# A change to a kernel

A Trainium2 kernel in raw Bass for eight cores. Each change is traced through the code before it is run; then its result is given, and at the end why.

## The inputs

The reference program's inputs, by name, type and shape, before any split over the cores:

~~~text
L0_attn_x: float32 [8, 512, 256]
L0_attn_norm_w: float32 [256]
L0_attn_norm_b: float32 [256]
L0_attn_in_w: float32 [256, 1024]
L0_attn_in_b: float32 [1024]
L0_attn_conv_w: float32 [512, 4]
L0_attn_conv_b: float32 [512]
L0_attn_bc_w: float32 [512, 32]
L0_attn_bc_b: float32 [32]
L0_attn_dtr_w: float32 [512, 16]
L0_attn_dtr_b: float32 [16]
L0_attn_dt_w: float32 [16, 512]
L0_attn_dt_b: float32 [512]
L0_attn_out_w: float32 [512, 256]
L0_attn_out_b: float32 [256]
L0_ffn_wqkv: float32 [2, 256, 1536]
L0_ffn_q_scale: float32 [2, 64]
L0_ffn_k_scale: float32 [2, 64]
L0_ffn_wo: float32 [2, 512, 256]
L0_ffn_ln_g: float32 [2, 256]
L0_ffn_ln_b: float32 [2, 256]
L0_ffn_w1: float32 [2, 256, 1364]
L0_ffn_b1: float32 [2, 1364]
L0_ffn_w2: float32 [2, 682, 256]
L0_ffn_b2: float32 [2, 256]
L1_attn_Wq: float32 [256, 1024]
L1_attn_Wk: float32 [256, 1024]
L1_attn_Wv: float32 [256, 1024]
L1_attn_Wf: float32 [256, 1024]
L1_attn_Wb: float32 [256, 16]
L1_attn_A_log: float32 [16]
L1_attn_dt_bias: float32 [1024]
L1_attn_Wg: float32 [256, 1024]
L1_attn_bg: float32 [1024]
L1_attn_Wo: float32 [1024, 256]
L1_attn_norm_w: float32 [64]
L1_ffn_W1: float32 [1024, 256]
L1_ffn_W2: float32 [256, 1024]
L1_ffn_ln_g: float32 [256]
L1_ffn_ln_b: float32 [256]
L1_ffn_router_W: float32 [128, 256]
L1_ffn_router_b: float32 [128]
L1_ffn_raw_U: float32 [128, 256]
L1_ffn_raw_V: float32 [128, 256]
L1_ffn_gamma: float32 [1, 1, 256]
~~~

## The kernel

This version passes the check below. Parts that the changes do not touch are left out, as marked.

~~~python
from contextlib import ExitStack
import numpy as np
import concourse.bass as bass
from concourse import mybir
F32 = mybir.dt.float32
BF16 = mybir.dt.bfloat16
ACT = mybir.ActivationFunctionType
ALU = mybir.AluOpType
AX = mybir.AxisListType.X
P = 128
CORES = 8
B, L, H = 1, 512, 256
NT = L // P
HC = H // P
LN_EPS = 1e-5
INNER, NS, CONV, DTR = 512, 16, 4, 16
IC = INNER // P
DEPTH, NH, DH, WIN = 2, 8, 64, 128
FI = NH * DH
FC = FI // P
HID = int(H * 4 * 2 / 3)
UC = -(-HID // P)
LAST = HID - (UC - 1) * P
QK_SCALE = 8.0
LH, LD = 16, 64
KD = LH * LD
KC = KD // P
# ... lines 28 to 30 left out
    half = np.arange(0, DH, 2, dtype=np.float32)
# ... lines 32 to 37 left out
    scale = base[None, :] ** power[:, None]
    scale = np.concatenate([scale, scale], -1)
# ... lines 40 to 46 left out
    after = (i[None, :] > i[:, None]).astype(np.float32)
# ... lines 48 to 59 left out
class Banks:
    def __init__(self, products, banks, filled, emptied):
        self.banks, self.filled_sem, self.emptied_sem = banks, filled, emptied
        self.place, self.by, self.nth, count = {}, [], [], {}
        for i, (key, engine) in enumerate(products):
            assert key not in self.place, key
            self.place[key] = i
            count[engine] = count.get(engine, 0) + 1
            self.by.append(engine)
            self.nth.append(count[engine])
    def bank(self, key):
        return self.banks[self.place[key] % len(self.banks)]
    def claim(self, pe, key):
        before = self.place[key] - len(self.banks)
        if before >= 0:
            pe.wait_ge(self.emptied_sem[self.by[before]], self.nth[before])
        return self.bank(key)
    def filled(self, eng, key):
        eng.wait_ge(self.filled_sem, self.place[key] + 1)
        return self.bank(key)
    def emptied(self, eng, key):
        i = self.place[key]
        eng.wait_ge(self.emptied_sem[self.by[i]], self.nth[i])
class Memory:
    ALIGN = 32
    def __init__(self, nc):
        self.nc, self.next = nc, -(-nc.sbuf_base // self.ALIGN) * self.ALIGN
        self.home, self.free = {}, {}
    def size(self, shape, dt):
        return -(-int(np.prod(shape[1:])) * mybir.dt.size(dt) // self.ALIGN) * self.ALIGN
    def place(self, name, shape, dt, at):
# ... lines 91 to 98 left out
    def over(self, homes, name, shape, dt=F32):
        for before, after in zip(homes, homes[1:]):
            assert self.home[before][1] == self.home[after][0], homes
        at = self.free.get(homes[0], self.home[homes[0]][0])
        self.free[homes[0]] = at + self.size(shape, dt)
        assert self.free[homes[0]] <= self.home[homes[-1]][1], (name, homes)
        return self.place(name, shape, dt, at)
class Tensors:
    pass
class Chain:
    def __init__(self, eng, sem):
        self.eng, self.sem, self.count = eng, sem, 0
    def __call__(self, instruction):
        self.count += 1
        instruction.then_inc(self.sem, 1)
        self.eng.wait_ge(self.sem, self.count)
def split3(ap, n):
    return ap.rearrange("p (a b) -> p a b", a=n)
def spread(column, shape):
# ... lines 118 to 132 stand in the diff
    out = [(("hT", 0, t), "act") for t in range(NT)]
    out += [(("q", 0, 0), "dve"), (("k", 0, 0), "dve"), (("v", 0, 0), "act")]
    for l in range(DEPTH):
# ... lines 136 to 151 left out
        else:
            out += [(("down", l, t), "dve") for t in range(NT)]
    return out
def ssm_products():
    out = [(("zT", c), "act") for c in range(HC)]
    out += [(("xb", f), "act") for f in range(IC)] + [(("z", f), "act") for f in range(IC)]
# ... lines 158 to 164 stand in the diff
        return mem.new("one_" + name, shape, dt)
    def sem(name):
        return ctx.enter_context(nc.semaphore("one_" + name))
# ... lines 168 to 172 left out
    wo = [sb(f"wo{l}", [P, FC, H]) for l in range(DEPTH)]
# ... lines 174 to 191 left out
    xs = sb("xs", [P, NT, H])
# ... lines 193 to 199 left out
    zs = sm[:, 0:2, :, :].rearrange("p i h k -> p (i h) k")
# ... lines 201 to 211 left out
    mv = sb("mv", [P, NT, 2])
    var = sb("var", [P, NT])
    rstd = sb("rstd", [P, NT])
# ... lines 215 to 220 left out
    xa = sb("xa", [P, IC, L])
    dt = sb("dt", [P, IC, L])
    bcr = sb("bcr", [NS, 3, L])
    rounded = bcr[:, 2, :].bitcast(BF16).rearrange("p (i t) -> p i t", i=2)
    left = scratch[0:NS]
# ... lines 226 to 234 stand in the diff
    later = stage_two_state(nc, ctx, mem, w, consts)
    memset_done = sem("memset_done")
    masks_ready = sem("masks_ready")
    rope_ready = sem("rope_ready")
# ... lines 239 to 245 stand in the diff
    x_again = sem("x_again")
    x_added = sem("x_added")
    dve_chain = sem("dve_chain")
    pool_chain = sem("pool_chain")
    var_ready = sem("var_ready")
    rstd_ready = sem("rstd_ready")
    xn_ready = sem("xn_ready")
    zn_ready = sem("zn_ready")
    opening = {name: sem("opening_" + name) for name in ("var", "rstd", "xn", "zn")}
# ... lines 255 to 261 left out
    n_ready = sem("n_ready")
    conv_ready = sem("conv_ready")
    xa_ready = sem("xa_ready")
    pre_ready = sem("pre_ready")
# ... lines 266 to 272 stand in the diff
    hc_ready = sem("hc_ready")
    y_added = sem("y_added")
# ... lines 275 to 295 left out
        for part in range(2):
# ... lines 297 to 315 left out
    loads["ssm_out"] = [(out_w[:], wide(w["L0_attn_out_w"])), (w2[1][LAST + 1:LAST + 2, UC - 1], w["L0_attn_out_b"].unsqueeze(0))]
    ORDER = ("x", "ident", "qkv0", "rope", "window", "ssm_in", "conv", "wo0", "ssm_rates", "ffn0", "qkv1", "wo1", "ffn1",
             "ssm_out")
    assert set(ORDER) == set(loads)
    loaded = {group: sem("loaded_" + group) for group in ORDER}
# ... lines 321 to 326 stand in the diff
    @block.sync
    def _(sp):
        with nc.allow_non_contiguous_dma(reason="per-feature vectors as columns, once"):
            for group in ORDER:
                for dst, src in loads[group]:
                    sp.dma_start(dst, src).then_inc(loaded[group], 16)
            sp.wait_ge(memset_done, 1)
            for l in range(DEPTH):
                for t in range(NT):
                    FB.emptied(sp, ("wo", l, t))
                    sp.dma_start(xs[:, t, 0:P], xf[:, t, 0:P]).then_inc(shifted[l][t], 16)
# ... lines 338 to 343 stand in the diff
                        load_next(sp, "queries")
                        FB.filled(sp, ("down", 0, NT - 1))
                        load_next(sp, "hidden")
                        load_next(sp, "setup")
# ... lines 348 to 354 left out
            sp.dma_start(xs[:], x_rows[0]).then_inc(x_again, 16)
# ... lines 356 to 358 left out
    def _(pe):
        def mm(out, lhsT, rhs, first, last):
            return pe.matmul(out, lhsT, rhs, start=first, stop=last)
        def close(product, banks):
            product.then_inc(banks.filled_sem, 1)
# ... lines 364 to 368 left out
        def ssm_inputs():
            pe.wait_ge(opening["zn"], NT)
# ... lines 371 to 389 left out
        def ssm_rates():
            MB.emptied(pe, ("BCR",))
            for c in range(IC):
                bank = MB.claim(pe, ("dt", c))
                close(mm(bank, dt_w[:, c * P:(c + 1) * P], bcr[:, 2, :], True, True), MB)
        def ssm_mean():
            bank = MB.claim(pe, ("mean",))
            pe.wait_ge(dt_ready, IC)
# ... lines 398 to 413 stand in the diff
            else:
                pe.wait_ge(opening["xn"], t + 1)
            rows = xf if l else xs
            turn(FB, ("hT", l, t), lambda c: rows[:, t, c * P:(c + 1) * P], HC)
# ... lines 418 to 433 left out
        def scores(l, t):
# ... lines 435 to 439 left out
            for p in range(0, PAIRS, 2):
# ... lines 441 to 445 left out
                for h in range(2):
                    for k in range(0 if t else 1, 2):
                        for i in range(2):
                            head = score_heads(p + i)[h]
                            rows = slice(i * DH, (i + 1) * DH)
# ... lines 451 to 469 left out
        def attend(l, t):
# ... lines 471 to 474 left out
            for h in range(NH):
                rows = slice(h % 2 * DH, (h % 2 + 1) * DH)
# ... lines 477 to 489 left out
        def ffn_in(l, t):
            pe.wait_ge(n_ready, l * NT + t + 1)
# ... lines 492 to 527 left out
        ssm_inputs()
        for l in range(DEPTH):
# ... lines 530 to 536 stand in the diff
                if t + 1 < NT:
                    project(l, t + 1, "qkv")
                if (l, t) == (0, 0):
# ... lines 540 to 557 stand in the diff
            ffn_in(l, NT - 1)
# ... lines 559 to 580 stand in the diff
                for t in range(NT):
                    ssm_out(t)
    @block.scalar
    def _(act):
        def run(out, src, func, **kw):
            return nc.scalar.activation(out, src, func, **kw)
        def free(instruction, banks):
            instruction.then_inc(banks.emptied_sem["act"], 1)
        def ssm_inputs():
            loads_done(act, "ssm_in")
            for c in range(HC):
                free(run(zT[:, c, :], MB.filled(act, ("zT", c)), ACT.Identity,
                         scale=cols["norm_w"][:, c:c + 1], bias=cols["norm_b"][:, c:c + 1]), MB)
# ... lines 594 to 596 left out
        def conv_silus():
            for f in range(IC):
                act.wait_ge(conv_ready, (CONV - 1) * IC + f + 1)
                run(xa[:, f, :], y[:, f, :], ACT.Silu).then_inc(xa_ready, 1)
# ... lines 601 to 611 left out
        def rate_exps():
            for c in range(IC):
                MB.emptied(act, ("dt", c))
                run(dt[:, c, :], dt[:, c, :], ACT.Exp).then_inc(e_ready, 1)
        def rate_logs():
# ... lines 617 to 641 stand in the diff
        def square(l, t, i):
            g = l * NT + t
# ... lines 644 to 648 left out
            run(sq, bank, ACT.Square).then_inc(sq_ready, 1)
# ... lines 650 to 654 left out
        def attention(l, t):
            g = l * NT + t
            lo = 0 if t else P
            def exps(p):
# ... lines 659 to 662 left out
                for h in range(2):
                    last = run(sm[:, p, h, lo:2 * P], bank[:, h, lo:], ACT.Exp, bias=nmax[:, p, h:h + 1],
                               accum_out=rsum[:, p, h:h + 1])
                free(last, FB)
            def take(p):
                src = FB.filled(act, ("pT", l, t, p)).rearrange("p (h k q) -> p h k q", h=2, k=2)
# ... lines 669 to 684 stand in the diff
            if t + 1 < NT:
                square(l, t + 1, 1)
            take(2)
# ... lines 688 to 702 stand in the diff
            if (l, t) == (0, 1):
# ... lines 704 to 706 left out
        def widen_sums(g):
            act.wait_ge(rinv_ready, g + 1)
            for a in range(2):
                pairs = rsum[:, 2 * a:2 * a + 2, :].rearrange("p b i -> p i b")
                dst = rwide[:, 2 * a * P:2 * (a + 1) * P].rearrange("p (i b d) -> p i b d", i=2, b=2)
                last = run(dst, pairs.unsqueeze(3).to_broadcast([P, 2, 2, DH]), ACT.Copy)
            last.then_inc(rwide_ready, 1)
        def stage_two_norms():
            later.loads_done(act, "queries", "setup")
            run(later.squares, later.ubasis[:], ACT.Square, accum_out=later.unit[:, 0:1]).then_inc(later.prep["squares"], 1)
            act.wait_ge(later.prep["squares"], 1)
            run(later.squares, later.vbasis[:], ACT.Square, accum_out=later.unit[:, 1:2]).then_inc(later.prep["squares"], 1)
            run(later.rate[:], later.rate[:], ACT.Exp).then_inc(later.prep["rate_exp"], 1)
        def stage_two_decays():
# ... lines 721 to 727 left out
            run(later.decay_all[:], rate[:, LH:], ACT.Exp, scale=float(P)).then_inc(later.prep["decays"], 1)
        def ffn_features(l, t):
            if t == 0:
                loads_done(act, f"ffn{l}")
            src = FB.filled(act, ("nT", l, t))
            for c in range(HC):
                at = l * HC + c
                last = run(hT_write[:, c, t * P:(t + 1) * P], src[:, c * P:(c + 1) * P], ACT.Identity,
                           scale=cols["ln_g"][:, at:at + 1], bias=cols["ln_b"][:, at:at + 1])
            free(last, FB)
        def ffn_gates(l):
# ... lines 739 to 752 stand in the diff
        square(0, 0, 0)
# ... lines 754 to 757 left out
        for l in range(DEPTH):
            for t in range(NT):
# ... lines 760 to 806 stand in the diff
                    if k == 0:
                        loads_done(dve, "conv")
                        MB.emptied(dve, ("xb", f))
                        ins = nc.vector.tensor_scalar(y[:, f, :], xb[:, f, 0:L], conv_w[:, f, 0:1],
                                                      cols["conv_b"][:, f:f + 1], ALU.mult, ALU.add)
                    else:
                        dve.wait_ge(conv_ready, (k - 1) * IC + f + 1)
                        ins = nc.vector.scalar_tensor_tensor(
                            out=y[:, f, :], in0=xb[:, f, k:k + L], scalar=conv_w[:, f, k:k + 1],
                            in1=y[:, f, :], op0=ALU.mult, op1=ALU.add)
                    ins.then_inc(conv_ready, 1)
        def rate_inputs():
            loads_done(dve, "ssm_rates")
            for c in range(IC):
                nc.vector.tensor_scalar(dt[:, c, :], MB.filled(dve, ("dt", c)), cols["dt_b"][:, c:c + 1],
                                        20.0, ALU.add, ALU.min).then_inc(MB.emptied_sem["dve"], 1)
# ... lines 823 to 827 left out
        def split_rows():
# ... lines 829 to 860 stand in the diff
                bank = FB.filled(dve, (name, l, t))
# ... lines 862 to 867 left out
                rows = qk[:, i, :].rearrange("p (h d) -> p h d", h=NH)
                dve.wait_ge(sq_ready, 2 * g + i + 1)
                tt(rows, heads, cos, ALU.mult)
                tt(turned.rearrange("p (h s d) -> p h s d", h=NH, s=2), swapped, sin, ALU.mult)\
                    .then_inc(FB.emptied_sem["dve"], 1)
# ... lines 873 to 876 left out
        def normalize(l, t):
            g = l * NT + t
            for i in range(2):
                rows = qk[:, i, :].rearrange("p (h d) -> p h d", h=NH)
                dve.wait_ge(rnorm_ready, 2 * g + i + 1)
                tt(rows, rows, spread(rnorm[:, i, :], [P, NH, DH]), ALU.mult).then_inc(qk_ready, 1)
        def attention(l, t):
            g = l * NT + t
            lo = 0 if t else P
            for p in range(PAIRS):
# ... lines 887 to 894 stand in the diff
                clip_rates()
# ... lines 896 to 899 left out
            if (l, t) == (0, 1):
# ... lines 901 to 922 stand in the diff
                stage_two_rates()
        def normalize_out(l, t):
            src = split3(FB.filled(dve, ("oT", l, t)), FC)
            FB.emptied(dve, ("rb", l, t))
            tt(oT[:], src, rbs[:], ALU.mult).then_inc(FB.emptied_sem["dve"], 1)
# ... lines 928 to 935 left out
        def stage_two_biases():
# ... lines 937 to 939 left out
            nc.vector.tensor_scalar(later.dtb[:], later.dtb[:], -1.0, None, ALU.mult).then_inc(later.prep["biases"], 1)
        def add_rows(key, t):
            if key == ("wo", 0, 0):
# ... lines 943 to 952 stand in the diff
            if f == 0:
                loads_done(dve, f"ffn{l}")
            bank = FB.filled(dve, ("up", l, f))
            FB.emptied(dve, ("gate", l, f))
            nc.vector.scalar_tensor_tensor(
                out=u[0:m, f, :], in0=bank[0:m, :], scalar=cols["b1"][0:m, at:at + 1],
                in1=gl[0:m, f % 2, :], op0=ALU.add, op1=ALU.mult).then_inc(FB.emptied_sem["dve"], 1)
# ... lines 960 to 963 left out
        for part in range(2):
            dve.memset(bcr_w[:, :, 32 * part + NS:32 * (part + 1)], 0.0)
        dve.memset(hid[32:64, (UC - 1) * L:UC * L], 1.0)
        dve.memset(one[:], 1.0)
        dve.memset(mean_w[:], 1.0 / INNER).then_inc(memset_done, 1)
        prepare = Chain(dve, setup_chain)
# ... lines 970 to 982 stand in the diff
            for i in range(2):
                s = scales[:, i, l, :]
                flip = split3(s, 2)[:, ::-1, :]
                tt(rope[:, l, 2 * i], table[:, 2 * i], s.unsqueeze(1).to_broadcast([P, NT, DH]), ALU.mult)
# ... lines 987 to 994 left out
        for l in range(DEPTH):
            for t in range(NT):
# ... lines 997 to 1020 stand in the diff
                stage_two_biases()
    @block.gpsimd
    def _(pool):
        norms, tiles = [0], [0]
        def inverse_roots(first=0, last=NT):
            norms[0] += 1
            pool.wait_ge(var_ready, norms[0])
            nc.gpsimd.tensor_tensor(rstd[:, first:last], var[:, first:last], neghalf[:, first:last], ALU.pow)\
                .then_inc(rstd_ready, 1)
        def inverse_norms(g):
            for i in range(2):
                pool.wait_ge(ssq_ready, 2 * g + i + 1)
                nc.gpsimd.tensor_scalar(ssq[:, i, :], ssq[:, i, :], 1e-24, None, ALU.max)\
                    .then_inc(pool_chain, 1)
                pool.wait_ge(pool_chain, 2 * g + i + 1)
# ... lines 1036 to 1069 stand in the diff
            nc.gpsimd.tensor_tensor(rstd[:], var[:], neghalf[:, 0:NT], ALU.pow).then_inc(opening["rstd"], 1)
        inverse_norms(0)
# ... lines 1072 to 1103 stand in the diff
        pool.wait_ge(later.prep["unit_max"], 1)
        nc.gpsimd.tensor_tensor(later.unit[:, 0:2], later.unit[:, 2:4], later.neghalf[:, 0:2], ALU.pow)\
            .then_inc(later.prep["unit_roots"], 1)
    def add_last(dve, t):
        key = ("down", DEPTH - 1, t)
        nc.vector.tensor_tensor(xf[:, t, :], xf[:, t, :], FB.filled(dve, key)[:, 0:H], ALU.add)\
            .then_inc(FB.emptied_sem["dve"], 1)
        FB.emptied(dve, key)
    before = Tensors()
    before.ident, before.xf, before.add_last = ident, xf, add_last
# ... lines 1114 to 1145 left out
def stage_two_state(nc, ctx, mem, w, consts):
    s = Tensors()
    def over(homes, *tensors):
        homes = [home if home in mem.home else "one_" + home for home in homes]
        return [mem.over(homes, "two_" + name, *form) for name, *form in tensors]
    def sem(name):
        return ctx.enter_context(nc.semaphore("two_" + name))
# ... lines 1153 to 1169 left out
    s.wo, = over(["vv", "qT"], ("wo", [P, KC, H]))
    s.w2t, s.beta, s.top, s.mass, s.kn, s.stat, s.mv, s.var, s.rstd = over(
        ["w1_1"], ("w2t", [P, FFC, H]), ("beta", [P, NT, LH]), ("top", [P, NT, TOPK]),
        ("mass", [P, 4, NT]), ("kn", [P, NT, LH]), ("stat", [P, NT, 6]), ("mv", [P, NT, 2]), ("var", [P, NT]),
        ("rstd", [P, NT]))
    s.xn, = over(["xs"], ("xn", [P, NT, H]))
    s.zn, = over(["hT"], ("zn", [P, NT, H]))
# ... lines 1177 to 1183 stand in the diff
    s.gate0, s.r = over(["w2_1", "out_w"], ("gate0", [P, KC // 2, L]), ("r", [P, NT, NB]))
    s.gate1, = over(["two_wk"], ("gate1", [P, KC // 2, L]))
    s.g0, = over(["two_wq"], ("g0", [P, KC // 2, L]))
    s.g1, = over(["bcr", "bc3"], ("g1", [P, KC // 2, L]))
# ... lines 1188 to 1213 left out
    for half in range(2):
        part = slice(half * LD, (half + 1) * LD)
# ... lines 1216 to 1219 left out
    s.prep = {step: sem("prep_" + step) for step in ("squares", "rate_exp", "rates", "unit_max", "unit_roots", "decays",
                                                     "decays_masked", "biases", "basis", "wo")}
    def loads_done(eng, *groups):
        for group in groups:
            eng.wait_ge(s.loaded[group], 16 * len(s.loads[group]))
# ... lines 1225 to 1229 left out
def stage_two(nc, ctx, block, ps, before, s, result):
    ident, xi = before.ident, before.xf
    wq, wk, wf, wg, wb, wo, w1t, w2t, router = s.wq, s.wk, s.wf, s.wg, s.wb, s.wo, s.w1t, s.w2t, s.router
# ... lines 1233 to 1235 left out
    xn, zn, xT, nT, qT, big, beta, r = s.xn, s.zn, s.xT, s.nT, s.qT, s.big, s.beta, s.r
    top, mass, k, v, vt, sqs, kn, kT, qd, sm = s.top, s.mass, s.k, s.v, s.vt, s.sqs, s.kn, s.kT, s.qd, s.sm
    og, ogg, osq, state, oT, stat, mv, var, rstd = s.og, s.ogg, s.osq, s.state, s.oT, s.stat, s.mv, s.var, s.rstd
# ... lines 1239 to 1244 left out
    QSLOTS = KC // 2
    def sem(name):
        return ctx.enter_context(nc.semaphore("two_" + name))
    BK = Banks(mixer_products(), [ps[:, (FFN_BANKS + i) % 8, :] for i in range(8)], sem("filled"),
# ... lines 1249 to 1251 left out
    var_ready = sem("var_ready")
    rstd_ready = sem("rstd_ready")
# ... lines 1254 to 1286 left out
        def mm(out, lhsT, rhs, first, last):
            return pe.matmul(out, lhsT, rhs, start=first, stop=last)
        def close(product):
            product.then_inc(BK.filled_sem, 1)
# ... lines 1291 to 1453 left out
        def run(out, src, func, **kw):
            return nc.scalar.activation(out, src, func, **kw)
# ... lines 1456 to 1498 left out
        run(alpha, alpha, ACT.Ln, bias=one[:]).then_inc(alpha_ready, 1)
# ... lines 1500 to 1525 left out
        chain = Chain(dve, dve_chain)
        def tt(out, a, b, op):
            return nc.vector.tensor_tensor(out, a, b, op)
        def by_head(ap):
            return ap.rearrange("p (h d) -> p h d", d=LD)
        def norm(src, dst, tiles, count, signal):
            cut = slice(tiles[0], tiles[-1] + 1)
            for t in tiles:
                last = nc.vector.bn_stats(stat[:, t, :], src[:, t, :])
            chain(last)
            for t in tiles:
                last = nc.vector.bn_aggr(mv[:, t, :], stat[:, t, :])
            chain(last)
            nc.vector.tensor_scalar(var[:, cut], mv[:, cut, 1], LN_EPS, None, ALU.add).then_inc(var_ready, 1)
            dve.wait_ge(rstd_ready, count)
            for t in tiles:
                nc.vector.tensor_scalar(dst[:, t, :], src[:, t, :], mv[:, t, 0:1], rstd[:, t:t + 1],
                                        ALU.subtract, ALU.mult).then_inc(signal, 1)
# ... lines 1544 to 1615 left out
        nc.vector.tensor_scalar(wo[:], wo[:], col[:, 2 * HC:2 * HC + 1], None, ALU.mult).then_inc(s.prep["wo"], 1)
# ... lines 1617 to 1631 left out
        chain(nc.vector.scalar_tensor_tensor(out=kn[:], in0=kn[:], scalar=256.0, in1=beta[:],
                                             op0=ALU.mult, op1=ALU.mult))
# ... lines 1634 to 1658 left out
        def tt(out, a, b, op):
            return nc.gpsimd.tensor_tensor(out, a, b, op)
        def by_head(ap):
            return ap.rearrange("p (h d) -> p h d", d=LD)
        def inverse_roots(tiles, count):
            cut = slice(tiles[0], tiles[-1] + 1)
            pool.wait_ge(var_ready, count)
            tt(rstd[:, cut], var[:, cut], neghalf[:, cut], ALU.pow).then_inc(rstd_ready, 1)
# ... lines 1667 to 1703 left out
        ps = ctx.enter_context(nc.psum_tensor("ps", [P, 8, 512], F32))
        block = ctx.enter_context(nc.Block())
        first, later = stage_one(nc, ctx, block, ps, mem, aps, aps["shape_constants"])
        stage_two(nc, ctx, block, ps, first, later, result)
def kernel(**inputs):
# ... lines 1709 to 1712 left out
    def given(name, value):
        a = np.ascontiguousarray(value)
        arrays[f"in_{name}"] = a
        aps[name] = nc.dram_tensor(f"in_{name}", a.shape, mybir.dt.from_np(a.dtype), kind="ExternalInput").ap()
# ... lines 1717 to 1730 left out
~~~

## The check

Each version is built for the chip and then run in the instruction-level simulator with its race detector on. The run must end, and the outputs must be finite and agree with the reference within bounds. A version can fail by a data race, a semaphore race, a deadlock, NaN or inf, wrong values, a read of memory that it has not written, or a refusal by the build. The simulator fills memory that was never written with NaN and refuses most reads of bytes that still belong to an earlier tile.

## Change 1, to the kernel above

~~~diff
--- before.py
+++ after.py
@@ -118,15 +118,17 @@
     return column.unsqueeze(2).to_broadcast(shape)
 ATT = [(l, t) for l in range(DEPTH) for t in range(NT)]
 PAIRS = FC
-FFN_BANKS = 5
+FFN_BANKS = 4
+DECAY_BANK = 6
 POOL_GATES = 2
-EARLY = 2
-STEPS = [(n, c) for n in range(NS) for c in range(IC)]
-FFN_ROWS = (3, 2)
-PLACES = [(0, NT - 1, 0), (0, NT - 1, 1)] + [("ffn", 0, i) for i in range(FFN_ROWS[0])] + ["layer"] \
-    + [(1, t, i) for t in range(NT) for i in range(2)] + [("ffn", 1, i) for i in range(FFN_ROWS[1])]
-ROW_AT = {place: n for n, place in enumerate(PLACES)}
-assert len(PLACES) == NS
+EARLY = 1
+POINTS = [(0, NT - 1, p) for p in "ABCD"] + [("ffn", 0, p) for p in ("norm", 0, 1, 2, 3, 4, 5, "down", "next")] \
+    + [("layer", 0), ("layer", 1)] + [(1, t, p) for t in range(NT - 1) for p in "BCD"] \
+    + [(1, NT - 1, p) for p in "BC"] + [("ffn", 1, p) for p in ("norm", 0, 1, 2, 3, 4)]
+HALF_AT = {point: j for j, point in enumerate(POINTS)}
+HALVES = 2 * NS
+SLOTS = 4
+assert len(POINTS) == HALVES
 def score_heads(p):
     return [4 * (p // 2) + 2 * i + p % 2 for i in range(2)]
 def block_products():
@@ -158,7 +160,7 @@
     out += [(("BCR",), "act")]
     out += [(("dt", c), "dve") for c in range(IC)] + [(("mean",), "dve")]
     for n in range(NS):
-        out += [(("Brow", n), "act"), (("Crow", n), "dve")]
+        out += [(("Crow", n), "dve")]
     return out
 def stage_one(nc, ctx, block, ps, mem, w, consts):
     def sb(name, shape, dt=F32):
@@ -226,9 +228,9 @@
     bc3 = sb("bc3", [64 + NS, 2, L], BF16)
     pick3 = sb("pick3", [64 + NS, NS], BF16)
     brow = sb("brow", [P, 2, L])
-    decay = sb("decay", [P, 4, L])
-    zT = decay[:, 0:HC, :]
-    st = sb("st", [P, 4, L])
+    st = sb("st", [P, 2 * SLOTS, L])
+    zT = st[:, 0:HC, :]
+    decay = ps[:, DECAY_BANK:DECAY_BANK + 2, :]
     bcr_w = sb("bcr_w", [P, IC, 64 + DTR])
     dt_w = sb("dt_w", [DTR, INNER])
     rbs = sb("rbs", [P, FC, P])
@@ -239,7 +241,7 @@
     setup_chain = sem("setup_chain")
     FB = Banks(block_products(), [ps[:, i, :] for i in range(FFN_BANKS)], sem("blk_filled"),
                {"act": sem("blk_act_emptied"), "dve": sem("blk_dve_emptied")})
-    MB = Banks(ssm_products(), [ps[:, i, :] for i in range(FFN_BANKS, 8)], sem("ssm_filled"),
+    MB = Banks(ssm_products(), [ps[:, i, :] for i in range(FFN_BANKS, DECAY_BANK)], sem("ssm_filled"),
                {"act": sem("ssm_act_emptied"), "dve": sem("ssm_dve_emptied")})
     xf_ready = sem("xf_ready")
     shifted = [[sem(f"shifted_{l}_{t}") for t in range(NT)] for l in range(DEPTH)]
@@ -266,7 +268,9 @@
     e_ready = sem("e_ready")
     sp_ready = sem("sp_ready")
     dt_ready = sem("dt_ready")
-    bc_split = sem("bc_split")
+    b_scaled = sem("b_scaled")
+    b_loaded = [sem(f"b_loaded_{i}") for i in range(2)]
+    c_split = sem("c_split")
     decay_ready = sem("decay_ready")
     bx_ready = sem("bx_ready")
     scanned = sem("scanned")
@@ -321,6 +325,10 @@
     def loads_done(eng, *groups):
         for group in groups:
             eng.wait_ge(loaded[group], 16 * len(loads[group]))
+    def load_row(eng, n):
+        if n >= 2:
+            eng.wait_ge(bx_ready, 2 * (n - 1))
+        eng.dma_start(brow[:, n % 2, :], bcr[n:n + 1, 0, :].to_broadcast([P, L])).then_inc(b_loaded[n % 2], 16)
     def load_next(sp, group):
         for dst, src in later.loads[group]:
             sp.dma_start(dst, src).then_inc(later.loaded[group], 16)
@@ -338,6 +346,10 @@
                     sp.dma_start(xs[1:P, t, P:H], xf[0:P - 1, t, P:H]).then_inc(shifted[l][t], 16)
                     before = xf[P - 1:P, t - 1, P:H] if t else zero_row
                     sp.dma_start(xs[0:1, t, P:H], before).then_inc(shifted[l][t], 16)
+                    if (l, t) == (0, NT - 2):
+                        sp.wait_ge(b_scaled, 1)
+                        load_row(sp, 0)
+                        load_row(sp, 1)
                     if (l, t) == (0, NT - 1):
                         FB.filled(sp, ("v", 0, NT - 1))
                         MB.filled(sp, ("dt", IC - 1))
@@ -398,16 +410,15 @@
             for c in range(IC):
                 last = mm(bank[0:NS, :], mean_w[:], dt[:, c, :], c == 0, c == IC - 1)
             close(last, MB)
-        def ssm_row(place):
-            if place not in ROW_AT:
+        def ssm_row(point):
+            j = HALF_AT.get(point)
+            if j is None or j % 2 == 0 and j or j == HALVES - 1:
                 return
-            n = ROW_AT[place]
+            n = (j + 1) // 2
             if n == 0:
-                pe.wait_ge(bc_split, 1)
-            pick = pick3[:, n:n + 1].to_broadcast([64 + NS, P])
-            for i, name in enumerate(("Brow", "Crow")):
-                bank = MB.claim(pe, (name, n))
-                close(mm(bank, pick, bc3[:, i, :], True, True), MB)
+                pe.wait_ge(c_split, 1)
+            bank = MB.claim(pe, ("Crow", n))
+            close(mm(bank, pick3[:, n:n + 1].to_broadcast([64 + NS, P]), bc3[:, 0, :], True, True), MB)
         def features(l, t):
             if l:
                 FB.emptied(pe, ("down", l - 1, t))
@@ -530,7 +541,7 @@
             turn_qk(l, 0)
             for t in range(NT):
                 scores(l, t)
-                ssm_row((l, t, 0))
+                ssm_row((l, t, "A"))
                 if (l, t) == (0, 1):
                     ssm_project("z", IC, range(IC - 1, IC))
                     ssm_rows()
@@ -540,18 +551,20 @@
                     ssm_project("z", IC, range(IC - 1))
                 if (l, t) == (0, 2):
                     ssm_mean()
+                ssm_row((l, t, "B"))
                 turn_p(l, t)
                 if (l, t) == (0, 1):
                     ssm_rates()
-                ssm_row((l, t, 1))
                 turn_sums(l, t)
                 attend(l, t)
+                ssm_row((l, t, "C"))
                 if t + 1 < NT:
                     turn_qk(l, t + 1)
                 attend_out(l, t)
+                ssm_row((l, t, "D"))
             for t in range(NT - 1):
                 ffn_in(l, t)
-            ssm_row(("ffn", l, 0))
+            ssm_row(("ffn", l, "norm"))
             FB.emptied(pe, ("nT", l, NT - 2))
             for f in range(EARLY):
                 ffn_hidden(l, f, slice(0, L - P))
@@ -559,22 +572,26 @@
             FB.emptied(pe, ("nT", l, NT - 1))
             for f in range(EARLY):
                 ffn_hidden(l, f, slice(L - P, L))
+            for f in range(EARLY):
+                ssm_row(("ffn", l, f))
             for f in range(EARLY, UC):
-                if f % 2 == 0:
-                    ssm_row(("ffn", l, f // 2))
                 ffn_hidden(l, f)
+                ssm_row(("ffn", l, f))
             if l + 1 < DEPTH:
                 n = l + 1
                 ffn_down(l, 0)
+                ssm_row(("ffn", l, "down"))
                 ffn_down(l, 1)
                 features(n, 0)
+                ssm_row(("ffn", l, "next"))
                 ffn_down(l, 2)
                 project(n, 0, "qk")
                 ffn_down(l, 3)
                 project(n, 0, "v")
+                ssm_row(("layer", 0))
                 for t in range(1, NT):
                     features(n, t)
-                ssm_row("layer")
+                ssm_row(("layer", 1))
             else:
                 for t in range(NT):
                     ffn_down(l, t)
@@ -617,25 +634,26 @@
             for c in range(IC):
                 act.wait_ge(e_ready, c + 1)
                 run(dt[:, c, :], dt[:, c, :], ACT.Ln, bias=one[:]).then_inc(sp_ready, 1)
-        def take_row(place):
-            if place not in ROW_AT:
-                return
-            n = ROW_AT[place]
-            src = MB.filled(act, ("Brow", n))
-            if n >= 2:
-                act.wait_ge(bx_ready, IC * (n - 1))
-            free(run(brow[:, n % 2, :], src, ACT.Copy), MB)
-        def decays(place, half=None):
-            if place not in ROW_AT:
-                return
-            n = ROW_AT[place]
-            for c in range(IC) if half is None else range(2 * half, 2 * half + 2):
+        def write_decays(j):
+            n, half = divmod(j, 2)
+            for c in (2 * half, 2 * half + 1):
                 i = n * IC + c
                 if i == 0:
                     act.wait_ge(dt_ready, IC)
-                if i >= 4:
-                    act.wait_ge(scanned, i - 3)
-                run(decay[:, i % 4, :], dt[:, c, :], ACT.Exp, scale=-(n + 1.0)).then_inc(decay_ready, 1)
+                if i >= 2:
+                    act.wait_ge(scanned, i - 1)
+                run(decay[:, i % 2, :], dt[:, c, :], ACT.Exp, scale=-(n + 1.0)).then_inc(decay_ready, 1)
+        def decays(point):
+            j = HALF_AT.get(point)
+            if j is None:
+                return
+            if j == 0:
+                write_decays(0)
+                load_row(act, 2)
+            if j % 2 and (j + 5) // 2 < NS:
+                load_row(act, (j + 5) // 2)
+            if j + 1 < HALVES:
+                write_decays(j + 1)
         def features(l, t):
             src = FB.filled(act, ("hT", l, t))[:, 0:HC * P]
             free(run(hT_write[:, :, t * P:(t + 1) * P], split3(src, HC), ACT.Copy), FB)
@@ -669,16 +687,16 @@
                 k = 0 if t else 1
                 first, last = score_heads(p)
                 free(run(pT[:, first:last + 1:2, k:2, :], src[:, :, k:2, :], ACT.Copy), FB)
-            decays((l, t, 0))
             for p in range(PAIRS):
                 exps(p)
                 if p == 1:
-                    take_row((l, t, 0))
+                    decays((l, t, "A"))
             if (l, t) == (0, 1):
                 ssm_rows()
             if t + 1 < NT:
                 square(l, t + 1, 0)
                 values(l, t + 1)
+            decays((l, t, "B"))
             take(0)
             take(1)
             widen_sums(g)
@@ -688,15 +706,14 @@
             take(3)
             if (l, t) == (0, 1):
                 rate_exps()
-            take_row((l, t, 1))
-            decays((l, t, 1), 0)
             src = FB.filled(act, ("rb", l, t))
             if g:
                 FB.emptied(act, ("oT",) + ATT[g - 1])
             free(run(rbs[:], split3(src, FC), ACT.Copy), FB)
-            decays((l, t, 1), 1)
+            decays((l, t, "C"))
             if t + 1 < NT:
                 turned_qk(l, t + 1)
+            decays((l, t, "D"))
             if (l, t) == (0, 0):
                 conv_silus()
                 gate_silus()
@@ -739,14 +756,12 @@
             for f in range(UC):
                 m = P if f < UC - 1 else LAST
                 at = (2 * l + 1) * UC + f
-                if f % 2 == 0:
-                    take_row(("ffn", l, f // 2))
-                    if f < 4:
-                        decays(("ffn", l, f // 2))
                 src = FB.filled(act, ("gate", l, f))
                 if f >= 2:
                     FB.emptied(act, ("up", l, f - 2))
                 free(run(gl[0:m, f % 2, :], src[0:m, :], ACT.Gelu, bias=cols["b1"][0:m, at:at + 1]), FB)
+                if f:
+                    decays(("ffn", l, f - 1))
         act.wait_ge(memset_done, 1)
         for t in range(NT):
             features(0, t)
@@ -760,47 +775,48 @@
                 attention(l, t)
             for t in range(NT - 1):
                 ffn_features(l, t)
+            decays(("ffn", l, "norm"))
             ffn_features(l, NT - 1)
             ffn_gates(l)
-            decays(("ffn", l, 2))
+            decays(("ffn", l, UC - 1))
             if l + 1 == DEPTH:
                 stage_two_decays()
             if l + 1 < DEPTH:
                 n = l + 1
                 features(n, 0)
+                decays(("ffn", l, "down"))
                 square(n, 0, 0)
+                decays(("ffn", l, "next"))
                 square(n, 0, 1)
                 values(n, 0)
                 for t in range(1, NT):
                     features(n, t)
-                take_row("layer")
-                decays("layer")
+                decays(("layer", 0))
                 turned_qk(n, 0)
+                decays(("layer", 1))
     @block.vector
     def _(dve):
         chain = Chain(dve, dve_chain)
         norms = [0]
         def tt(out, a, b, op):
             return nc.vector.tensor_tensor(out, a, b, op)
-        def norm(src, dst, signal, tiles=range(NT), opened=None):
+        def norm_statistics(src, tiles, step, ready):
             cut = slice(tiles[0], tiles[-1] + 1)
-            step = prepare if opened else chain
             for t in tiles:
                 last = nc.vector.bn_stats(stat[:, t, :], src[:, t, :])
             step(last)
             for t in tiles:
                 last = nc.vector.bn_aggr(mv[:, t, :], stat[:, t, :])
             step(last)
-            nc.vector.tensor_scalar(var[:, cut], mv[:, cut, 1], LN_EPS, None, ALU.add)\
-                .then_inc(opening["var"] if opened else var_ready, 1)
-            if opened:
-                dve.wait_ge(opening["rstd"], opened)
-            else:
-                norms[0] += 1
-                dve.wait_ge(rstd_ready, norms[0])
+            nc.vector.tensor_scalar(var[:, cut], mv[:, cut, 1], LN_EPS, None, ALU.add).then_inc(ready, 1)
+        def norm_rows(src, dst, tiles, signal):
             for t in tiles:
                 nc.vector.tensor_scalar(dst[:, t, :], src[:, t, :], mv[:, t, 0:1], rstd[:, t:t + 1],
                                         ALU.subtract, ALU.mult).then_inc(signal, 1)
+        def opening_norm(src, dst, signal, count):
+            norm_statistics(src, range(NT), prepare, opening["var"])
+            dve.wait_ge(opening["rstd"], count)
+            norm_rows(src, dst, range(NT), signal)
         def convolve(*taps):
             for k in taps:
                 for f in range(IC):
@@ -829,32 +845,29 @@
             MB.emptied(dve, ("BCR",))
             tt(bcr[:, 0, :], bcr[:, 0, :], MB.filled(dve, ("mean",))[0:NS, :], ALU.mult)\
                 .then_inc(MB.emptied_sem["dve"], 1)
-            MB.emptied(dve, ("mean",))
-            rows = bcr[:, 0:2, :]
-            chain(nc.vector.tensor_copy(bc3[0:NS], rows))
-            chain(tt(left, rows, bc3[0:NS], ALU.subtract))
-            chain(nc.vector.tensor_copy(rounded, left))
-            nc.vector.tensor_copy(bc3[32:32 + NS], rounded)
-            tt(bc3[64:64 + NS], left, rounded, ALU.subtract).then_inc(bc_split, 1)
-        def scans(place, halves=(0, 1)):
-            if place not in ROW_AT:
+            rows, part = bcr[:, 1, :], rounded[:, 0, :]
+            chain(nc.vector.tensor_copy(bc3[0:NS, 0, :], rows))
+            chain(tt(left[:, 0, :], rows, bc3[0:NS, 0, :], ALU.subtract))
+            chain(nc.vector.tensor_copy(part, left[:, 0, :]))
+            nc.vector.tensor_copy(bc3[32:32 + NS, 0, :], part)
+            tt(bc3[64:64 + NS, 0, :], left[:, 0, :], part, ALU.subtract).then_inc(c_split, 1)
+        def scans(point):
+            j = HALF_AT.get(point)
+            if j is None:
                 return
-            for half in halves:
-                first = ROW_AT[place] * IC + 2 * half
-                pair = (first, first + 1)
-                for i in pair:
-                    dve.wait_ge(decay_ready, i + 1)
-                    dve.wait_ge(bx_ready, i + 1)
-                    s = st[:, i % 4, :]
-                    nc.vector.tensor_tensor_scan(s, decay[:, i % 4, :], s, 0.0, ALU.mult, ALU.add)\
-                        .then_inc(scanned, 1)
-                for i in pair:
-                    n, c = STEPS[i]
-                    crow = MB.filled(dve, ("Crow", n))
-                    dve.wait_ge(scanned, i + 1)
-                    dst = y[:, c, :] if n == 0 else st[:, i % 4, :]
-                    ins = tt(dst, st[:, i % 4, :], crow, ALU.mult)
-                    ins.then_inc(MB.emptied_sem["dve"] if c == IC - 1 else hc_ready, 1)
+            n, half = divmod(j, 2)
+            slot = 2 * (j % SLOTS)
+            dve.wait_ge(bx_ready, j + 1)
+            for c in (2 * half, 2 * half + 1):
+                i = n * IC + c
+                dve.wait_ge(decay_ready, i + 1)
+                s = st[:, slot + c % 2, :]
+                nc.vector.tensor_tensor_scan(s, decay[:, i % 2, :], s, 0.0, ALU.mult, ALU.add).then_inc(scanned, 1)
+            crow = MB.filled(dve, ("Crow", n)).unsqueeze(1).to_broadcast([P, 2, L])
+            dve.wait_ge(scanned, n * IC + 2 * half + 2)
+            dst = st[:, slot:slot + 2, :] if n else y[:, 2 * half:2 * half + 2, :]
+            ins = tt(dst, st[:, slot:slot + 2, :], crow, ALU.mult)
+            ins.then_inc(MB.emptied_sem["dve"] if half else hc_ready, 1)
         def rotate(l, t):
             g = l * NT + t
             for i, name in enumerate("qk"):
@@ -887,8 +900,9 @@
                 bank = split3(FB.filled(dve, ("s", l, t, p)), 2)
                 nc.vector.tensor_reduce(nmax[:, p, :], bank[:, :, lo:], AX, ALU.max, negate=True)\
                     .then_inc(smax_ready, 1)
-                if t and p == 1:
-                    scans((l, t - 1, 1), (1,))
+                if p == 1:
+                    scans((l, t, "A"))
+            scans((l, t, "B"))
             if (l, t) == (0, 0):
                 convolve(0)
             if (l, t) == (0, 2):
@@ -901,22 +915,23 @@
                 rate_inputs()
             if (l, t) == (0, 0):
                 convolve(1)
-            scans((l, t, 0), (0,))
-            if t + 1 < NT:
+            if t < NT - 1:
+                scans((l, t, "C"))
                 normalize(l, t + 1)
-            if (l, t) == (0, 0):
-                convolve(2, 3)
-            normalize_out(l, t)
-            scans((l, t, 0), (1,))
-            if t == NT - 1:
-                ffn_norm(l, range(NT - 1))
-                add_rows(("wo", l, t), t)
-                ffn_norm(l, range(NT - 1, NT))
-            scans((l, t, 1), (0,))
-            if t < NT - 1:
+                if (l, t) == (0, 0):
+                    convolve(2, 3)
+                normalize_out(l, t)
+                scans((l, t, "D"))
                 add_rows(("wo", l, t), t)
             else:
-                scans((l, t, 1), (1,))
+                early = norm_starts(l, range(NT - 1))
+                scans((l, t, "C"))
+                norm_ends(early)
+                normalize_out(l, t)
+                add_rows(("wo", l, t), t)
+                scans((l, t, "D"))
+                scans(("ffn", l, "norm"))
+                norm_ends(norm_starts(l, range(NT - 1, NT)))
             if (l, t) == (0, 2):
                 split_rows()
             if (l, t) == (1, 0):
@@ -943,10 +958,16 @@
                 dve.wait_ge(xf_ready, 1)
             tt(xf[:, t, :], xf[:, t, :], FB.filled(dve, key)[:, 0:H], ALU.add)\
                 .then_inc(FB.emptied_sem["dve"], 1)
-        def ffn_norm(l, tiles):
+        def norm_starts(l, tiles):
             for t in tiles:
                 dve.wait_ge(shifted[l][t], 16 * 3)
-            norm(xs, xs, n_ready, tiles)
+            norm_statistics(xs, tiles, chain, var_ready)
+            norms[0] += 1
+            return tiles, norms[0]
+        def norm_ends(begun):
+            tiles, count = begun
+            dve.wait_ge(rstd_ready, count)
+            norm_rows(xs, xs, tiles, n_ready)
         def hidden(l, f):
             m = P if f < UC - 1 else LAST
             at = 2 * l * UC + f
@@ -970,13 +991,13 @@
         prepare(dve.memset(pick3[:], 0.0))
         prepare(dve.memset(bc3[:], 0.0))
         loads_done(dve, "x")
-        norm(xs, xs, opening["xn"], opened=1)
+        opening_norm(xs, xs, opening["xn"], 1)
         loads_done(dve, "ident")
         for i in range(3):
             nc.vector.tensor_copy(pick3[32 * i:32 * i + NS, :], ident[0:NS, 0:NS])
         nc.vector.tensor_copy(ident_bf[:], ident)
         dve.wait_ge(opening["xn"], NT)
-        norm(xs, zs, opening["zn"], opened=2)
+        opening_norm(xs, zs, opening["zn"], 2)
         loads_done(dve, "rope")
         table = rope_table.rearrange("p (k t d) -> p k t d", k=4, t=NT)
         for l in range(DEPTH):
@@ -997,24 +1018,23 @@
                 attention(l, t)
             for f in range(UC):
                 hidden(l, f)
-                if f < 4:
-                    scans(("ffn", l, f // 2), (f % 2,))
-            scans(("ffn", l, 2), (0,))
+                scans(("ffn", l, f))
             if l == 0:
                 add_rows(("down", l, 0), 0)
+                scans(("ffn", l, "down"))
                 add_rows(("down", l, 1), 1)
-                scans(("ffn", l, 2), (1,))
+                scans(("ffn", l, "next"))
                 add_rows(("down", l, 2), 2)
                 rotate(1, 0)
                 add_rows(("down", l, 3), 3)
+                scans(("layer", 0))
                 normalize(1, 0)
-                scans("layer")
+                scans(("layer", 1))
             else:
-                scans(("ffn", l, 2), (1,))
                 dve.wait_ge(x_again, 16)
                 tt(xf[:], xf[:], xs[:], ALU.add).then_inc(x_added, 1)
                 dve.wait_ge(x_added, 1)
-                dve.wait_ge(y_added, (NS - 1) * IC)
+                dve.wait_ge(y_added, HALVES - 2)
                 for c in range(POOL_GATES, IC):
                     MB.emptied(dve, ("z", c))
                     tt(y[:, c, :], y[:, c, :], xb[:, c, CONV - 1:], ALU.mult).then_inc(gated_ready, 1)
@@ -1036,34 +1056,37 @@
                 nc.gpsimd.tensor_tensor(rnorm[:, i, :], ssq[:, i, :], neghalf[:], ALU.pow)\
                     .then_inc(rnorm_ready, 1)
         def inputs(j):
-            for i in (2 * j, 2 * j + 1):
-                n, c = STEPS[i]
-                MB.emptied(pool, ("Brow", n))
-                if i >= 4 + IC:
-                    pool.wait_ge(y_added, i - 4 - IC + 1)
-                nc.gpsimd.tensor_tensor(st[:, i % 4, :], brow[:, n % 2, :], xa[:, c, :], ALU.mult)\
-                    .then_inc(bx_ready, 1)
-        def product_ready(i):
-            n, c = STEPS[i]
-            if c == IC - 1:
+            n, half = divmod(j, 2)
+            slot = 2 * (j % SLOTS)
+            pool.wait_ge(b_loaded[n % 2], 16 * (n // 2 + 1))
+            if j - SLOTS >= 2:
+                pool.wait_ge(y_added, j - SLOTS - 1)
+            row = brow[:, n % 2, :].unsqueeze(1).to_broadcast([P, 2, L])
+            nc.gpsimd.tensor_tensor(st[:, slot:slot + 2, :], row, xa[:, 2 * half:2 * half + 2, :], ALU.mult)\
+                .then_inc(bx_ready, 1)
+        def sums(j):
+            n, half = divmod(j, 2)
+            slot = 2 * (j % SLOTS)
+            if half:
                 MB.emptied(pool, ("Crow", n))
             else:
-                pool.wait_ge(hc_ready, n * (IC - 1) + c + 1)
-        def sums(j):
-            for i in (2 * j, 2 * j + 1):
-                n, c = STEPS[i]
-                product_ready(i)
-                if n == 0:
-                    continue
-                if n >= 2:
-                    pool.wait_ge(y_added, i - 2 * IC + 1)
-                nc.gpsimd.tensor_tensor(y[:, c, :], y[:, c, :], st[:, i % 4, :], ALU.add).then_inc(y_added, 1)
-        def row_inputs(place, half):
-            if place in ROW_AT:
-                inputs(2 * ROW_AT[place] + half)
-        def row_sums(place, half):
-            if place in ROW_AT:
-                sums(2 * ROW_AT[place] + half)
+                pool.wait_ge(hc_ready, n + 1)
+            if n == 0:
+                return
+            if n >= 2:
+                pool.wait_ge(y_added, j - 3)
+            rows = y[:, 2 * half:2 * half + 2, :]
+            nc.gpsimd.tensor_tensor(rows, rows, st[:, slot:slot + 2, :], ALU.add).then_inc(y_added, 1)
+        def rows(point):
+            j = HALF_AT.get(point)
+            if j is None:
+                return
+            if j == 0:
+                for i in range(SLOTS):
+                    inputs(i)
+            sums(j)
+            if j + SLOTS < HALVES:
+                inputs(j + SLOTS)
         pool.wait_ge(memset_done, 1)
         for i in range(2):
             pool.wait_ge(opening["var"], i + 1)
@@ -1072,32 +1095,25 @@
         nc.gpsimd.tensor_copy(xf[:], xs[:]).then_inc(xf_ready, 1)
         for l in range(DEPTH):
             for t in range(NT):
-                row_inputs((l, t, 0), 0)
-                row_inputs((l, t, 0), 1)
+                rows((l, t, "A"))
+                rows((l, t, "B"))
                 if t + 1 < NT:
                     inverse_norms(l * NT + t + 1)
-                row_sums((l, t, 0), 0)
-                if t == NT - 1:
+                else:
                     inverse_roots(0, NT - 1)
-                row_inputs((l, t, 1), 0)
-                row_sums((l, t, 0), 1)
-                if t == NT - 1:
-                    inverse_roots(NT - 1, NT)
-                row_inputs((l, t, 1), 1)
-                row_sums((l, t, 1), 0)
-                row_sums((l, t, 1), 1)
-            for i in range(FFN_ROWS[l]):
-                for half in range(2):
-                    row_inputs(("ffn", l, i), half)
-                for half in range(2):
-                    row_sums(("ffn", l, i), half)
+                rows((l, t, "C"))
+                rows((l, t, "D"))
+            inverse_roots(NT - 1, NT)
+            rows(("ffn", l, "norm"))
+            for f in range(UC):
+                rows(("ffn", l, f))
+            rows(("ffn", l, "down"))
+            rows(("ffn", l, "next"))
             if l == 0:
                 inverse_norms(NT)
                 for half in range(2):
-                    row_inputs("layer", half)
-                for half in range(2):
-                    row_sums("layer", half)
-        pool.wait_ge(y_added, (NS - 1) * IC)
+                    rows(("layer", half))
+        pool.wait_ge(y_added, HALVES - 2)
         for c in range(POOL_GATES):
             MB.emptied(pool, ("z", c))
             nc.gpsimd.tensor_tensor(y[:, c, :], y[:, c, :], xb[:, c, CONV - 1:], ALU.mult).then_inc(gated_ready, 1)
@@ -1177,7 +1193,7 @@
     s.xT, = over(["brow"], ("xT", [P, HC, L]))
     s.nT, = over(["qk"], ("nT", [P, HC, L]))
     s.qT, = over(["xa", "dt"], ("qT", [P, KC, L]))
-    s.big, = over(["decay", "st"], ("big", [P, KC, L]))
+    s.big, = over(["st"], ("big", [P, KC, L]))
     s.k, = over(["xb", "y"], ("k", [P, NT, KD]))
     s.v, = over(["hid", "scratch"], ("v", [P, NT, KD]))
     s.kT, = over(["kT"], ("kT", [P, KC, P]))
~~~

### Trace

1. Hunks in order, without judgement.
- Constants: `FFN_BANKS` 5 to 4, `DECAY_BANK = 6`, `EARLY` 2 to 1. `POINTS`/`HALF_AT`/`HALVES`/`SLOTS` replace `PLACES`/`ROW_AT`.
- `ssm_products`: `Brow` products dropped.
- Buffers: SBUF `decay` removed, `st` becomes 8 rows of L, `zT` moves onto `st[:, 0:HC]`, `decay` becomes PSUM banks 6 and 7, `MB` gets banks 4 and 5.
- Semaphores: `bc_split` goes; `b_scaled`, `b_loaded[0..1]` and `c_split` come.
- `load_row`: a DMA from a row of `bcr` to `brow[:, n % 2]`.
- SP: a wait on `b_scaled` and rows 0 and 1, inside `(0, NT - 2)`.
- PE: `ssm_row` by half steps, `Crow` only.
- ACT: `take_row` removed; `write_decays` and `decays` issue exponentials and row DMAs.
- DVE: norm split into parts, `split_rows` for C only, `scans` by half, call sites moved.
- Pool: `inputs`, `sums` and `rows` work on two-row slots.
- Stage two: `big` lies over `st` alone.

2. Do the points number 32? HID = int(682.67) = 682, so UC = 6. The list has 4 + 9 + 2 + 9 + 2 + 6 = 32 entries, and HALVES = 2 * 16 = 32. The assertion holds. Indices: (0,3,A) is 0, ("ffn",0,"norm") is 4, ("layer",0) is 13, (1,0,B) is 15, ("ffn",1,4) is 31.

3. Does PE give every `Crow` once and in order? The return is taken for even nonzero j and for 31. j = 0 gives n = 0, j = 1 gives n = 1, j = 15 gives n = 8, j = 29 gives n = 15. That is 16 products. With two banks, `Crow n` waits for `Crow n-2`, which DVE empties at half 2n-3, before PE's point 2n-1. Order and claim agree.

4. Are decays in PSUM legal and guarded? `run(decay[:, i % 2, :], dt[:, c, :], ACT.Exp, ...)` writes fp32, which the Trainium skill's PSUM page allows ScalarE. The scan has one PSUM input, `decay`, and one SBUF input, `st`; the product has one, `crow`, so the one-PSUM-input limit on that page is met. Guard: i = 2 waits `scanned` >= 1, i = 32 waits >= 31, i = 63 waits >= 62. Each time that is the scan which read the same bank (i - 2). The two engines use different banks at other times.

5. Are the `st` slots safe? `slot = 2 * (j % SLOTS)` gives 0, 2, 4, 6, 0. `inputs(4)` comes after `sums(0)`, which waits `hc_ready` >= 1, the C product of half 0. `inputs(6)` waits `y_added` >= 1, the sum of half 2 from slot 4. `inputs(31)` needs 26; half 27's sum is number 26, because halves 0 and 1 add none. Final total is 30 = HALVES - 2. These counts are consistent.

6. Space: old `decay` plus `st` was 4 + 4 rows of 2048 bytes per partition, 16384 bytes. New `st` is 8 rows, 16384. `big` is KC * L * 4 = 8 * 512 * 4 = 16384. It fits exactly.

7. Who allows the first `brow` bytes to be written? `load_row(eng, 0)` runs on SP behind `sp.wait_ge(b_scaled, 1)`. The value it must follow is the scaled B row in `bcr[:, 0, :]`, written in `split_rows` by
`tt(bcr[:, 0, :], bcr[:, 0, :], MB.filled(dve, ("mean",))[0:NS, :], ALU.mult)` with `.then_inc(MB.emptied_sem["dve"], 1)`.
That increment goes to the bank semaphore, not to `b_scaled`.

8. Does another line increment `b_scaled`? The name enters the program with this diff, at `b_scaled = sem("b_scaled")`. The added lines of `split_rows` end in `chain(...)` increments on `dve_chain` and in `.then_inc(c_split, 1)`. The other added increments go to `b_loaded[n % 2]`, `decay_ready`, `scanned`, `bx_ready`, `y_added`, `hc_ready`, MB's dve and filled semaphores, `ready` and `signal`. The `ready` argument is passed `opening["var"]` or `var_ready`; `signal` is passed `opening["xn"]`, `opening["zn"]` or `n_ready`. None of these is `b_scaled`. Left-out lines are unchanged from a version that had no such semaphore, so none of them can raise it. The value stays 0.

9. What follows from 0? SP can never pass `sp.wait_ge(b_scaled, 1)`. Rows 0 and 1 are not issued. Pool at (0,3,"A") would enter `rows`, j = 0, `inputs(0)`, and wait for `b_loaded[0]` >= 16 with a value of 0. The only other loads come from ACT: `load_row(act, 2)` after `write_decays(0)` first waits `bx_ready` >= 2, which Pool alone raises.

10. Does that stall spread? DVE at `scans((0, 3, "A"))` would wait for `bx_ready` >= 1. ACT would stand at `bx_ready` >= 2. PE would then need FB products emptied by ACT and DVE. SP's shifts for (0,3), which `norm_starts` awaits only later, are stuck too. No engine can release SP, on any schedule.

11. Could something fail earlier? `zT` on `st[:, 0:2]` is overwritten first by `inputs(0)`, which the run never reaches, so no race arises there. FB on four banks keeps the claim rule of `Banks`; the middle of `block_products`, where EARLY matters, is left out. The row DMA repeats one source partition; the Trainium skill's DMA page says a source may repeat. `left[:, 0, :]` fits because `left` matched a two-row operand earlier. Nothing printed gives a build refusal.

12. Weighing: slot counts, decay banks, points and space agree. The certain fault is the wait on a semaphore that no instruction raises, on SP at (0, NT - 2). A race from the shift to four FB banks is only conceivable in lines left out. The forecast is a hang with SP, Pool, DVE and ACT waiting.

Verdict before the run: it deadlocks (chance of passing: 3 in 100).

### Result

The version was refused by the build.

~~~text
ValueError: Cannot broadcast partition dimension for SBTensorHandle or PSumTensorHandle
  line 1722, in program: first, later = stage_one(nc, ctx, block, ps, mem, aps, aps["shape_constants"])
  line 335, in stage_one: @block.sync
  line 351, in _: load_row(sp, 0)
  line 331, in load_row: eng.dma_start(brow[:, n % 2, :], bcr[n:n + 1, 0, :].to_broadcast([P, L])).then_inc(b_loaded[n % 2], 16)
~~~

## Trying a fix

The build stops at `load_row(sp, 0)`. In `bcr[n:n + 1, 0, :].to_broadcast([P, L])` dimension 0 is an SBUF partition, and the message refuses to broadcast it; the change's new `load_row` sets this off. A DRAM row can carry that repeat, so the scaled B rows need one store to DRAM and a completed wait.
Two further faults stand behind it. Steps 7 to 9 found that nothing raises `b_scaled`; `MB.emptied(sp, ("mean",))` follows the scaling product itself.
Shrinking `MB` from three banks to two makes `z` 2 claim the bank of `z` 0. ACT likely empties that in `gate_silus`, after `attention(0, 0)` has taken products which PE issues only after `z` 2. Three `z` products fitted three banks; one, `z` 2, is to move to (0, 1).

~~~diff
--- before.py
+++ after.py
@@ -269,5 +269,6 @@
     sp_ready = sem("sp_ready")
     dt_ready = sem("dt_ready")
-    b_scaled = sem("b_scaled")
+    b_stored = sem("b_stored")
+    b_rows = nc.dram_tensor("one_b_rows", [NS, L], F32, kind="Internal").ap()
     b_loaded = [sem(f"b_loaded_{i}") for i in range(2)]
     c_split = sem("c_split")
@@ -329,5 +330,5 @@
         if n >= 2:
             eng.wait_ge(bx_ready, 2 * (n - 1))
-        eng.dma_start(brow[:, n % 2, :], bcr[n:n + 1, 0, :].to_broadcast([P, L])).then_inc(b_loaded[n % 2], 16)
+        eng.dma_start(brow[:, n % 2, :], b_rows[n:n + 1, :].to_broadcast([P, L])).then_inc(b_loaded[n % 2], 16)
     def load_next(sp, group):
         for dst, src in later.loads[group]:
@@ -348,5 +349,7 @@
                     sp.dma_start(xs[0:1, t, P:H], before).then_inc(shifted[l][t], 16)
                     if (l, t) == (0, NT - 2):
-                        sp.wait_ge(b_scaled, 1)
+                        MB.emptied(sp, ("mean",))
+                        sp.dma_start(b_rows, bcr[:, 0, :]).then_inc(b_stored, 16)
+                        sp.wait_ge(b_stored, 16)
                         load_row(sp, 0)
                         load_row(sp, 1)
@@ -544,10 +547,10 @@
                 ssm_row((l, t, "A"))
                 if (l, t) == (0, 1):
-                    ssm_project("z", IC, range(IC - 1, IC))
+                    ssm_project("z", IC, range(IC - 2, IC))
                     ssm_rows()
                 if t + 1 < NT:
                     project(l, t + 1, "qkv")
                 if (l, t) == (0, 0):
-                    ssm_project("z", IC, range(IC - 1))
+                    ssm_project("z", IC, range(IC - 2))
                 if (l, t) == (0, 2):
                     ssm_mean()
~~~

The store follows the DVE scaling, and rows 0 and 1 follow its full count of 16. ACT's row 2 follows Pool's use of row 0, so it is ordered behind the store too. The `z` products keep their order, and each claims a bank already freed or about to be. Risks are the internal DRAM tensor, its row broadcast, and left-out claims on four FB banks or two MB banks. A pass is somewhat more likely than not. Chance of passing: 60 in 100.

The patched version passed the check.

The run confirms that the DRAM row passes the build and that the first loads are now released; the patched version was not run on a chip. The patch cures the build fault and the missing increment. It gives up the direct SBUF copy for a store that SP waits out, and `z` 2 moves to (0, 1). Only that product moves, since `z` 3 was in (0, 1) already. That move rests on a guess at left-out lines, and no run tested it alone.

## Why change 1 failed

The builder accepts no broadcast along dim 0 of an SBUF or PSUM tensor, because that dim is the partition; the rule comes from its message. Before the change no DMA made this repeat: PE spread each B row over the partitions with the `Brow` product, and ACT copied it into `brow`.

The second fault has its own rule: a wait for a count needs an instruction that raises that semaphore. The old B path needed no such wait on SP, since PE waited for `bc_split`, which the last DVE subtraction raised. In the patched version the scaling product's own bank count takes that place.

On a chip. The build refuses this version, so no program exists and nothing reaches a chip.

The trace in hindsight. Step 11 went wrong. It says "The row DMA repeats one source partition; the Trainium skill's DMA page says a source may repeat" and then "Nothing printed gives a build refusal." The page's remark is about a source access pattern that names an element more than once. The step took from it that the builder would stretch dim 0 of an SBUF operand, and the message refuses that. `pick3[:, n:n + 1].to_broadcast([64 + NS, P])` and `column.unsqueeze(2).to_broadcast(shape)` leave dim 0 alone.

Steps 7 to 9 are right about `b_scaled`: nothing increments it. That hang was not seen, because the build stopped first, so the forecast of a hang in step 12 was wrong. Step 11 also weighs the cut of FB to four banks but not that of MB from three to two. Whether the `z` products would have stalled there depends on left-out lines, and no run shows it. The counts in steps 2 to 6 hold.

To carry over. When a change repeats an operand with `to_broadcast`, as in a DMA that fans one SBUF row out to 128 partitions, check which dim is stretched: the builder refuses dim 0 of an SBUF or PSUM tensor, while a row of a DRAM tensor may be repeated that way. Then find the instruction that raises each new semaphore.
